# Graph layer: normalised nodes, top-16 edge attention per node, residual output

A Trainium2 kernel in Tile, and a series of changes to it. Each change is traced through the code, then its result is given.

The sizes are N = 12,500 nodes and M = 200,000 edges, so NL = 24, G = 131 groups of up to twelve 128-edge columns, and NB = 25 blocks of up to 512 nodes. The beginning loads `x`, takes row statistics on VectorE, applies Relu on ScalarE and stores the result in the DRAM tile `h_tab`; GpSimd gathers source rows into `hs`, and `m_r` holds each edge's clamped node offset and its square, stored to `m_rows`. The main loop runs from step -2 to `END` = 126: TensorE forms masked scores in PSUM, VectorE finds the top 16, ScalarE takes exponentials, and TensorE sums the weighted rows, which are collected per block, multiplied by the weights and stored. Flags in `any_i` choose a general path under `tc.If` when the edges do not suit the windows. Tile orders the engines by the reads and writes it tracks, by the slots of each tag, and by the manual dependencies the code adds.

## The inputs

The reference program's inputs, by name, type and shape:

~~~text
x: float32 [12500, 128]
src: int32 [200000]
dst: int32 [200000]
edge_weight: float32 [200000]
L0_gnn_W_self: float32 [128, 128]
L0_gnn_W_msg: float32 [128, 128]
L0_gnn_W_Q: float32 [128, 128]
L0_gnn_W_K: float32 [128, 128]
~~~

## The kernel

This version passes the check below.

~~~python
import math
from contextlib import ExitStack
import concourse.bass as bass
import concourse.tile as tile
from concourse import mybir
from concourse.bass import ds
from concourse.masks import make_identity
from concourse._compat import with_exitstack
F32 = mybir.dt.float32
BF16 = mybir.dt.bfloat16
I32 = mybir.dt.int32
U32 = mybir.dt.uint32
U8 = mybir.dt.uint8
AF = mybir.ActivationFunctionType
OP = mybir.AluOpType
AX = mybir.AxisListType
SP = mybir.EngineType.SP
ACT = mybir.EngineType.Activation
PSUM = bass.MemoryType.PSUM
P = 128
TOPK = 16
EPS = 1e-5
NEG = -(2.0 ** 120)
FLOOR = -(2.0 ** 119)
GC = 12
NQ = 4
QC = GC // NQ
QN = P // NQ
SQ = 32
HALO = 64
QE = QC * P
HW = QE + HALO
WB = -(-HW // P)
CPR = 14
GPR = 2
MID = QN // 2 - 1
BIG = 2.0 ** 110
CUT = -(2.0 ** 109)
LOW = -(2.0 ** 126)
RAW = 6
XRUN = 5
HB = 10
QB = 4
TURNED = 6
SG = 2
BN = 512
BT = BN // P
REACH = 64
MQ = REACH + QN // 2
MA = 2 * REACH + QN
def largest_divisor(n, most):
    return max(d for d in range(1, most + 1) if n % d == 0)
def bc(ap, n):
    return ap.unsqueeze(2).to_broadcast([ap.shape[0], ap.shape[1], n])
def upper(ap):
    return ap.bitcast(BF16).rearrange("p (n two) -> p n two", two=2)[:, :, 1]
@with_exitstack
def gnn_layer(
    ctx: ExitStack,
    tc: tile.TileContext,
    x: bass.AP,
    src: bass.AP,
    dst: bass.AP,
    ew: bass.AP,
    w_self: bass.AP,
    w_msg: bass.AP,
    w_q: bass.AP,
    w_k: bass.AP,
    out: bass.AP,
):
    nc = tc.nc
    N, D = x.shape
    (M,) = src.shape
    assert D == P and N >= BN and M < 1 << 24
    NT = -(-N // P)
    LAST = N - (NT - 1) * P
    CH = -(-M // P)
    G = -(-CH // GC)
    U = NQ * G
    NL = N * QE // M
    assert NL * M == N * QE
    NB = -(-N // BN)
    assert (CH - GC * (G - 1)) % QC == 0
    UV = -(-M // QE)
    RW = CPR * P
    RR = -(-CH // CPR)
    RF = M // RW
    REM = M - RF * RW
    assert RR <= P and RF > 1 and (REM == 0 or REM >= P)
    CW = max(GC * (G + 1), RR * CPR)
    DW = GPR * GC * P
    DR = -(-G // GPR)
    DL = HALO + DW + P
    DF = M // DW
    DK = DF if M > DF * DW else DF - 1
    NW = GPR * NQ
    assert DR <= P and DK > 1 and DK * DW + P <= M and DK == DR - 1
    RG = 4
    assert DR * GPR % RG == 0
    const = ctx.enter_context(tc.tile_pool(name="const", bufs=1))
    dram = ctx.enter_context(tc.tile_pool(name="dram", bufs=1, space=bass.MemoryType.DRAM))
    psum = ctx.enter_context(tc.tile_pool(name="psum", bufs=1, space=PSUM))
    h_tab = dram.tile([N, D], F32, name="h_tab")
    m_rows = dram.tile([DR * GPR, NQ * 2 * HW], BF16, name="m_rows")
    h_edges = dram.tile([M, D], F32, name="h_edges")
    def bank(tag, bufs):
        return psum.tile([P, 512], F32, tag=tag, bufs=bufs, name=tag)
    ident = const.tile([P, P], F32, name="ident")
    ones = const.tile([P, 1], F32, name="ones")
    nvec = const.tile([P, 1], F32, name="nvec")
    nmod = const.tile([P, 1], F32, name="nmod")
    apart = const.tile([2 * NQ + 1, P], BF16, name="apart")
    rels = [const.tile([2 * NQ + 1, RG * HW], BF16, name=f"rels{i}") for i in range(2)]
    qh = [const.tile([P, NQ * QN], F32, name=f"qh{i}") for i in range(QB)]
    wt = [const.tile([P, WB * P], F32, name=f"wt{i}") for i in range(3)]
    wT = [const.tile([P, WB * P], F32, name=f"wT{i}") for i in range(2)]
    acc = psum.tile([P, 4, P], F32, name="acc")
    a_qk = const.tile([P, P], F32, name="a_qk")
    wselfT = const.tile([P, P], F32, name="wselfT")
    wmsgT = const.tile([P, P], F32, name="wmsgT")
    idx_all = const.tile([P, CW], I32, name="idx_all")
    dec_all = const.tile([P, CW], F32, name="dec_all")
    row_i = const.tile([1, U], I32, name="row_i")
    any_i = const.tile([1, 1], I32, name="any_i")
    uns = const.tile([1, 1], F32, name="uns")
    rows_pool = ctx.enter_context(tc.tile_pool(name="rows", bufs=1))
    own = [min(GC, CH - GC * g) for g in range(G)]
    T = [{} for _ in range(G)]
    def gather(g, j0, j1, index, table=h_tab):
        if j0 == 0:
            T[g]["hs"] = rows_pool.tile([P, GC, D], F32, name="hs", bufs=HB)
        for j in range(j0, j1):
            d = nc.gpsimd.indirect_dma_start(
                out=T[g]["hs"][:, j, :], out_offset=None, in_=table[0:N, :],
                in_offset=bass.IndirectOffsetOnAxis(ap=index(j), axis=0))
        return d
    AT_ONCE = 32
    SYNC = mybir.DependencyInfo(mybir.DependencyClass.Sync, mybir.DependencyReason.DATA)
    pe = {}
    def gathers_begun(gs, table):
        for g in gs:
            gather(g, 0, own[g], lambda j: idx_all[:, GC * g + j:GC * g + j + 1], table)
    def mm(*args, **how):
        pe["last"] = nc.tensor.matmul(*args, **how)
    def turn(*args):
        pe["last"] = nc.tensor.transpose(*args)
    def gather_next(g):
        gather(g, 0, own[g], lambda j: idx_all[:, GC * g + j:GC * g + j + 1])
    def row_stats(pool, rows, n, name, between=lambda: None):
        st = pool.tile([rows.shape[0], n, 6], F32, bufs=1, name=f"st{name}")
        for t in range(n):
            if t == 3:
                between()
            nc.vector.bn_stats(st[:, t, :], rows[:, t, :])
        (m0, v0), (m1, v1) = ((st[:, :, k], st[:, :, k + 1]) for k in (1, 4))
        sm = pool.tile([rows.shape[0], n], F32, bufs=1, name=f"sm{name}")
        dm = pool.tile([rows.shape[0], n], F32, bufs=1, name=f"dm{name}")
        rs = pool.tile([rows.shape[0], n], F32, bufs=1, name=f"rs{name}")
        nc.vector.tensor_sub(dm, m0, m1)
        nc.vector.tensor_add(sm, m0, m1)
        nc.vector.scalar_tensor_tensor(dm, dm, D / 4.0, dm, op0=OP.mult, op1=OP.mult)
        nc.vector.tensor_add(rs, v0, v1)
        nc.vector.tensor_add(rs, rs, dm)
        nc.vector.tensor_scalar(rs, rs, 1.0 / D, EPS, op0=OP.mult, op1=OP.add)
        nc.scalar.sqrt(rs, rs)
        return rs, sm
    norms = []
    def normed(rows, n0, n1, rs, sm):
        if n0 == 0:
            nc.vector.reciprocal(rs, rs)
            nc.vector.scalar_tensor_tensor(sm, sm, -0.5, rs, op0=OP.mult, op1=OP.mult)
        for t in range(n0, n1):
            norms.append(nc.scalar.activation(rows[:, t, :], rows[:, t, :], AF.Relu, bias=sm[:, t:t + 1],
                                              scale=rs[:, t:t + 1]))
    def raw_stats(g):
        T[g]["raw"] = row_stats(rows_pool, T[g]["hs"], own[g], f"r{g % 2}")
    def raw_normed(g):
        normed(T[g]["hs"], 0, own[g], *T[g]["raw"])
    B = [{} for _ in range(NB)]
    tiles_of = lambda b: -(-(min(N, BN * (b + 1)) - BN * b) // P)
    def block_loaded(into, table, b):
        n = min(N, BN * (b + 1)) - BN * b
        full = n // P
        if full:
            nc.sync.dma_start(into[:, 0:full, :],
                              table[BN * b:BN * b + P * full, :].rearrange("(t p) d -> p t d", p=P))
        if n > P * full:
            nc.sync.dma_start(into[0:n - P * full, full, :], table[BN * b + P * full:BN * b + n, :])
    def load_h(b, table=h_tab):
        B[b]["hb"] = hb = rows_pool.tile([P, BT, D], F32, name="hb", bufs=2)
        if BN * (b + 1) > N:
            nc.vector.memset(hb, 0.0)
        block_loaded(hb, table, b)
    later = []
    order = ctx.enter_context(ExitStack())
    order.enter_context(tc.manual_schedule())
    HP = largest_divisor(N, P)
    HT = N // HP
    sizes, left = [], HT
    for n in (5, 10, 20, 25, 25, 15):
        sizes.append(min(n, left))
        left -= sizes[-1]
    sizes = [n for n in sizes + [left] if n]
    cuts = [(a, b) for a, b in ((0, HP - HP % 16), (HP - HP % 16, HP)) if a < b]
    by_part = lambda a: a[0:N, :].rearrange("(p t) d -> p t d", t=HT)
    with tc.tile_pool(name="edges", bufs=1) as ep, ExitStack() as stage:
        prep = stage.enter_context(tc.tile_pool(name="prep", bufs=1))
        src_r = ep.tile([RR, RW], I32, name="src_r")
        dst_r = ep.tile([DR, DL], I32, name="dst_r")
        ew_r = src_r.bitcast(F32)
        m_r = ep.tile([DR, NW, 2, HW], BF16, name="m_r")
        b_i = ep.tile([1, U], I32, name="b_i")
        bad = ep.tile([P, 4], F32, name="bad")
        row = ep.tile([1, 2, U + 1], F32, name="row")
        line = ep.tile([1, UV], F32, name="line")
        ws = [ep.tile([P, P], F32, name=f"w{k}_sb") for k in range(4)]
        def sixteens(a, b):
            m = b - (b - a) % 16
            return [(p, q) for p, q in ((a, m), (m, b)) if p < q]
        def load_rows(t, a):
            for p0, p1 in sixteens(0, RF):
                nc.sync.dma_start(t[p0:p1, 0:RW], a[p0 * RW:p1 * RW].rearrange("(p c) -> p c", c=RW))
            if REM:
                nc.sync.dma_start(t[RF:RF + 1, 0:REM], a[RF * RW:M].rearrange("(p c) -> p c", p=1))
                nc.sync.dma_start(t[RF:RF + 1, REM:RW], a[0:RW - REM].rearrange("(p c) -> p c", p=1))
        def to_columns(rows, lo, put):
            for j0 in range(0, CPR, 4):
                j1 = min(j0 + 4, CPR)
                pt = bank("t", 2)
                for j in range(j0, j1):
                    nc.tensor.transpose(pt[:, (j - j0) * RR:(j - j0 + 1) * RR],
                                        rows[:, lo + j * P:lo + (j + 1) * P], ident[0:RR, 0:RR])
                put(lambda t: t[:, j0:j1, :],
                    pt[:, 0:(j1 - j0) * RR].rearrange("e (j p) -> e j p", p=RR))
        load_rows(src_r, src)
        nc.sync.dma_start(b_i[:, 1:UV], bass.AP(dst.tensor, dst.offset + QE - 1, [[QE, 1], [QE, UV - 1]]))
        make_identity(nc, ident)
        nc.gpsimd.iota(nvec, pattern=[[0, 1]], base=0, channel_multiplier=1,
                       allow_small_or_imprecise_dtypes=True)
        nc.gpsimd.iota(dst_r, pattern=[[1, DL]], base=1 << 21, channel_multiplier=0)
        nc.gpsimd.memset(dst_r[0:1, 0:HALO], -1)
        nc.gpsimd.iota(line, pattern=[[NL, UV]], base=0, channel_multiplier=0,
                       allow_small_or_imprecise_dtypes=True)
        def load_dst():
            nc.sync.dma_start(dst_r[0:1, HALO:DL], dst[0:DW + P].rearrange("(p c) -> p c", p=1))
            for p0, p1 in sixteens(1, DK):
                nc.sync.dma_start(dst_r[p0:p1, :],
                                  bass.AP(dst.tensor, dst.offset + p0 * DW - HALO, [[DW, p1 - p0], [1, DL]]))
            nc.sync.dma_start(dst_r[DK:DK + 1, 0:HALO + M - DK * DW],
                              dst[DK * DW - HALO:M].rearrange("(p c) -> p c", p=1))
        xs, t = [], 0
        for i, n in enumerate(sizes):
            xg = prep.tile([HP, n, D], F32, name=f"xg{i}")
            for k in range(0, n, XRUN):
                m = min(n, k + XRUN)
                for a, b in cuts:
                    nc.sync.dma_start(xg[a:b, k:m, :], by_part(x)[a:b, t + k:t + m, :])
            xs.append((t, n, xg))
            t += n
            if i == 2:
                load_h(0, x)
            if i == 3:
                load_dst()
        for t, w in zip(ws, (w_q, w_k, w_self, w_msg)):
            nc.sync.dma_start(t, w)
        nc.vector.memset(ones, 1.0)
        for t in rels:
            nc.vector.memset(t, 1.0)
        nc.vector.memset(bad, 0.0)
        nc.vector.memset(row, 0.0)
        nc.vector.memset(row[:, 0, UV:U + 1], float(N))
        nc.vector.memset(dec_all[:, RR * CPR:CW], 0.0)
        src_f = src_r.bitcast(F32)[:, 0:RW]
        nc.vector.tensor_copy(src_f[:, 0:4 * P], src_r[:, 0:4 * P])
        nc.vector.tensor_copy(src_f[:, 4 * P:], src_r[:, 4 * P:RW])
        by_chunk = lambda t: t[:, 0:RR * CPR].rearrange("e (p j) -> e j p", j=CPR)
        to_columns(src_f, 0, lambda at, p: nc.vector.tensor_copy(at(by_chunk(idx_all)), p))
        gathers_begun(range(RAW), x)
        load_rows(ew_r, ew)
        stat = {0: row_stats(prep, xs[0][2], sizes[0], "x0")}
        def finish(i):
            t0, n, xg = xs[i]
            normed(xg, 0, n, *stat[i])
            for a, b in cuts:
                nc.sync.dma_start(by_part(h_tab)[a:b, t0:t0 + n, :], xg[a:b])
        first, count = row[:, 0, 0:U], row[:, 1, 0:U]
        side = ep.tile([P, NQ + 1], F32, name="side")
        lane = ep.tile([P, NQ], F32, name="lane")
        form = ep.tile([P, 2 * NQ + 1], F32, name="form")
        dst_f = dst_r.bitcast(F32)
        near = m_r[:, :, 0, :]
        def lanes_made():
            for t in qh:
                nc.vector.memset(t, 0.0)
            for t in wt:
                nc.vector.memset(t[:, HW:], 0.0)
            nc.vector.memset(side, 0.0)
            for k in range(NQ):
                nc.vector.tensor_scalar(side[:, k:k + 1], nvec, QN * k - 0.5, None, op0=OP.is_gt)
            nc.vector.tensor_sub(lane, side[:, 0:NQ], side[:, 1:NQ + 1])
            nc.vector.tensor_reduce(nmod, side[:, 1:NQ], axis=AX.X, op=OP.add)
            nc.vector.scalar_tensor_tensor(nmod, nmod, -float(QN), nvec, op0=OP.mult, op1=OP.add)
            mid = ep.tile([P, 1], F32, name="mid")
            nc.vector.tensor_scalar(mid, nmod, -float(MID), None, op0=OP.add)
            of_part = form[:, 0:2 * NQ].rearrange("p (k c) -> p k c", c=2)
            nc.vector.tensor_scalar(of_part[:, :, 0], lane, mid, 2.0 * BIG, op0=OP.mult, op1=OP.mult)
            nc.vector.tensor_scalar(of_part[:, :, 1], lane, -BIG, None, op0=OP.mult)
            nc.vector.scalar_tensor_tensor(form[:, 2 * NQ:2 * NQ + 1], mid, -BIG, mid, op0=OP.mult, op1=OP.mult)
        def firsts_made():
            nc.vector.tensor_scalar(row[:, 0, 1:UV], b_i[:, 1:UV], 1.0, None, op0=OP.add)
            nc.vector.tensor_sub(count, row[:, 0, 1:U + 1], first)
            nc.vector.tensor_copy(row_i, first)
            nc.vector.tensor_sub(line, row[:, 0, 0:UV], line)
        def nears_begun():
            nc.vector.tensor_copy(dst_f, dst_r)
            for w in range(NW):
                c = HALO + QE * w
                nc.vector.tensor_scalar(near[:, w, :], dst_f[:, c:c + HW], dst_f[:, c - 1:c], float(MID + 1),
                                        op0=OP.subtract, op1=OP.subtract)
        def nears_made():
            nc.vector.tensor_scalar(near, near, -float(MID + 1), float(MID + 1), op0=OP.max, op1=OP.min)
        ahead = {1: lanes_made, 2: firsts_made}
        def between(i):
            if i in ahead:
                ahead[i]()
            finish(i)
        for i in range(len(xs)):
            if i + 1 < len(xs):
                stat[i + 1] = row_stats(prep, xs[i + 1][2], sizes[i + 1], f"x{i + 1}", lambda: between(i))
            else:
                raw_stats(0)
                finish(i)
        gathers_begun(range(RAW, HB), h_tab)
        block0 = row_stats(rows_pool, B[0]["hb"], BT, "b0")
        raw_stats(1)
        nears_begun()
        nears_made()
        pw = bank("s", 3)
        nc.tensor.matmul(pw[:, 0:P], lhsT=ws[0], rhs=ws[1], start=True, stop=True)
        nc.tensor.transpose(pw[:, P:2 * P], ws[2], ident)
        nc.tensor.transpose(pw[:, 2 * P:3 * P], ws[3], ident)
        raw_normed(0)
        nc.scalar.mul(a_qk, pw[:, 0:P], 1.0 / math.sqrt(D))
        nc.scalar.copy(wselfT, pw[:, P:2 * P])
        nc.scalar.copy(wmsgT, pw[:, 2 * P:3 * P])
        pb = bank("s", 3)
        nc.tensor.transpose(pb[0:2 * NQ + 1, 0:P], form, ident)
        nc.scalar.copy(apart, pb[0:2 * NQ + 1, 0:P])
        normed(B[0]["hb"], 0, BT, *block0)
        raw_normed(1)
        decays = []
        to_columns(ew_r, 0, lambda at, p: decays.append(
            nc.scalar.activation(at(by_chunk(dec_all)), p, AF.Exp, scale=-1.0)))
        nc.scalar.activation(m_r[:, :, 1, :], near, AF.Square)
        nc.sync.dma_start(m_rows.rearrange("(r g) c -> r (g c)", g=GPR), m_r.rearrange("r w k c -> r (w k c)"))
        fell = ep.tile([DR, 1], F32, name="fell")
        drops = src_r.bitcast(BF16)[0:DR, 0:DW]
        nc.vector.scalar_tensor_tensor(drops, dst_f[:, HALO - 1:HALO - 1 + DW], 0.0, dst_f[:, HALO:HALO + DW],
                                       op0=OP.add, op1=OP.is_gt, accum_out=fell)
        spill = ep.tile([DR, NW], F32, name="spill")
        ends_at = lambda c: dst_f[:, c:c + DW - QE + 1:QE]
        c = HALO + QE
        nc.vector.tensor_tensor(spill, ends_at(c - 1), ends_at(c + HALO), op=OP.is_equal)
        nc.vector.tensor_reduce(bad[0:DR, 2:3], spill, axis=AX.X, op=OP.add)
        nc.vector.tensor_copy(bad[0:DR, 1:2], fell)
        flags = ep.tile([1, 4], F32, name="flags")
        nc.vector.tensor_reduce(flags[:, 0:1], count, axis=AX.X, op=OP.max)
        nc.vector.tensor_scalar(flags[:, 0:1], flags[:, 0:1], float(QN - 1), None, op0=OP.is_gt)
        nc.vector.tensor_tensor(line, line, line, op=OP.mult)
        nc.vector.tensor_reduce(flags[:, 1:2], line, axis=AX.X, op=OP.max)
        nc.vector.tensor_scalar(flags[:, 1:2], flags[:, 1:2], (REACH + 0.5) ** 2, None, op0=OP.is_gt)
        nc.vector.tensor_reduce(bad[0:1, 3:4], flags[:, 0:2], axis=AX.X, op=OP.add)
        badc = rows_pool.tile([P, 4], F32, name="badc")
        nc.vector.tensor_copy(badc, bad)
    def all_checked():
        pb = bank("t", 2)
        nc.tensor.matmul(pb[0:1, 0:4], lhsT=ones, rhs=badc, start=True, stop=True)
        total = rows_pool.tile([1, 1], F32, name="total")
        nc.vector.tensor_reduce(total, pb[0:1, 0:4], axis=AX.X, op=OP.add)
        nc.vector.tensor_scalar(any_i, total, 1.0, None, op0=OP.min)
        nc.vector.tensor_scalar(uns, pb[0:1, 1:2], 1.0, None, op0=OP.min)
    later += [all_checked]
    def to_out(pool, po, hT_cols, agg, rden, x_t):
        agn = pool.tile([P, D], F32, name="agn")
        nc.scalar.activation(agn, agg, AF.Copy, scale=rden)
        nc.tensor.transpose(po[:, 0:P], agn, ident)
        aggT = pool.tile([P, P], F32, name="aggT")
        nc.scalar.copy(aggT, po[:, 0:P])
        nc.tensor.matmul(po[:, P:2 * P], lhsT=hT_cols, rhs=wselfT, start=True, stop=False)
        nc.tensor.matmul(po[:, P:2 * P], lhsT=aggT, rhs=wmsgT, start=False, stop=True)
        o = pool.tile([P, D], F32, name="o")
        nc.vector.scalar_tensor_tensor(o, po[:, P:2 * P], 0.0, x_t, op0=OP.max, op1=OP.add)
        return o
    def softmax_rest(pool, v16):
        top = pool.tile([P, 1], F32, name="top")
        nc.vector.tensor_scalar(top, v16[:, 0:1], FLOOR, None, op0=OP.max)
        nm = pool.tile([P, 1], F32, name="nm")
        nc.vector.tensor_scalar(nm, top, -1.0, None, op0=OP.mult)
        e16 = pool.tile([P, TOPK], F32, name="e16")
        den = pool.tile([P, 1], F32, name="den")
        nc.scalar.activation(e16, v16, AF.Exp, bias=nm, accum_out=den)
        rden = pool.tile([P, 1], F32, name="rden")
        nc.vector.tensor_scalar(rden, den, 0.25, None, op0=OP.max)
        nc.vector.reciprocal(rden, rden)
        return top, e16, rden
    with tc.tile_pool(name="win", bufs=2) as win:
        starts = {}
        def behind(d, product):
            if product is not None:
                tc.add_manual_dep(d.ins, product.ins.name, SYNC, reason="behind the last of some products")
        def starts_known(g):
            n = min(SG, G - g)
            valid = min(NQ * n, UV - NQ * g)
            _, found = nc.values_load_multi_w_load_instructions(
                row_i[0:1, NQ * g:NQ * g + valid], engines=[ACT], min_val=0, max_val=N,
                skip_runtime_bounds_check_because="nodes' numbers")
            for k, st in enumerate(found):
                starts[NQ * g + k] = st
        def at_window(u, base, cols):
            st = nc.s_assert_within(starts[u] - base, 0, cols - QN, skip_runtime_bounds_check_because="told by line")
            return ds(st, QN)
        windows = lambda g: own[g] // QC
        def h_turned(b):
            B[b]["ph"] = po = bank("o", 2)
            for t in range(tiles_of(b)):
                turn(po[:, t * P:(t + 1) * P], B[b]["hb"][:, t, :], ident)
        def h_out(b):
            n = tiles_of(b) * P
            B[b]["hT"] = win.tile([P, BN], F32, name="hT", bufs=4)
            nc.scalar.copy(B[b]["hT"][:, 0:n], B[b]["ph"][:, 0:n])
        def q_made(b):
            n = tiles_of(b) * P
            B[b]["pq"] = po = bank("o", 2)
            mm(po[:, 0:n], lhsT=a_qk, rhs=B[b]["hT"][:, 0:n], start=True, stop=True)
        def q_window(b):
            if "q" not in B[b]:
                B[b]["q"] = win.tile([P, MQ + BN + MQ], F32, name="qw", bufs=4)
            return B[b]["q"]
        def q_out(b):
            n = tiles_of(b) * P
            po = B[b]["pq"]
            nc.scalar.copy(q_window(b)[:, MQ:MQ + n], po[:, 0:n])
            if b:
                nc.scalar.copy(q_window(b - 1)[:, MQ + BN:], po[:, 0:MQ])
            if b + 1 < NB:
                nc.scalar.copy(q_window(b + 1)[:, 0:MQ], po[:, BN - MQ:BN])
        def placed(g):
            if g % SG == 0:
                starts_known(g)
            for h in range(windows(g)):
                u = NQ * g + h
                b = (NL * u + QN // 2) // BN
                d = nc.scalar.copy(qh[g % QB][:, QN * h:QN * (h + 1)],
                                   B[b]["q"][:, at_window(u, BN * b - MQ, MQ + BN + MQ)])
                if h == 0 and g >= QB:
                    behind(d, T[g - QB]["scored"])
            T[g]["placed"] = d
        def load_rels(g):
            if g % RG == 0:
                d = nc.sync.dma_start(rels[g // RG % 2][0:2 * NQ, :].rearrange("k (g c) -> k g c", g=RG),
                                  m_rows[g:g + RG, :].rearrange("g (k c) -> k g c", k=2 * NQ))
                if g >= 2 * RG:
                    behind(d, T[g - RG - 1]["scored"])
        def scaled(g, *js):
            for j in js:
                if j == 0:
                    T[g]["hd"] = win.tile([P, GC, D], F32, name="hd", bufs=2)
                if j < own[g]:
                    T[g]["scaled", j] = nc.scalar.activation(T[g]["hd"][:, j, :], T[g]["hs"][:, j, :], AF.Copy,
                                                             scale=dec_all[:, GC * g + j:GC * g + j + 1])
        def turned_begun(g):
            if "hdT" not in T[g]:
                T[g]["hdT"] = win.tile([P, GC * P + HALO], F32, name="hdT", bufs=4)
                if g == G - 1:
                    nc.vector.memset(T[g]["hdT"][:, own[g] * P:own[g] * P + HALO], 0.0)
        def edges_turned(g, *ks):
            turned_begun(g)
            into = T[g]["hdT"][:, 0:GC * P].rearrange("p (c e) -> p c e", e=P)
            for k in ks:
                a, b = SQ * (k // 4), SQ * (k % 4)
                T[g]["turned"] = nc.vector.transpose(into[b:b + SQ, :, a:a + SQ], T[g]["hd"][a:a + SQ, :, b:b + SQ])
        def edges_by_turns(g, c):
            n = min(4, own[g] - c)
            if n > 0:
                turned_begun(g)
                pt = bank("t", 2)
                for j in range(n):
                    turn(pt[:, j * P:(j + 1) * P], T[g]["hd"][:, c + j, :], ident)
                    if j == 0:
                        behind(pe["last"], T[g]["scaled", c + n - 1])
                out = nc.vector.tensor_copy if c == 0 else nc.scalar.copy
                T[g]["turned"] = out(T[g]["hdT"][:, c * P:(c + n) * P], pt[:, 0:n * P])
        def edges_over(g):
            if g:
                T[g - 1]["over"] = nc.scalar.copy(T[g - 1]["hdT"][:, GC * P:], T[g]["hdT"][:, 0:HALO])
        def scores(g, *hs):
            if 0 in hs:
                T[g]["ps"] = bank("s", 3)
            ps = T[g]["ps"]
            for h in hs:
                if h == 0:
                    mm(ps[:, 0:HW], lhsT=apart, rhs=rels[g // RG % 2][:, HW * (g % RG):HW * (g % RG + 1)],
                       start=True, stop=True)
                    for what in ("placed", "turned"):
                        behind(pe["last"], T[g].get(what))
                    if NQ - 1 in hs:
                        behind(pe["last"], T[g].get("over"))
                if h < windows(g):
                    mm(ps[QN * h:QN * (h + 1), 0:HW], lhsT=qh[g % QB][:, QN * h:QN * (h + 1)],
                       rhs=T[g]["hdT"][:, QE * h:QE * h + HW], start=False, stop=True, skip_group_check=True)
                    T[g]["scored"] = pe["last"]
        def searched(g, between=lambda: None):
            best_begun(g)
            first_out(g)
            exps(g)
            between()
            second(g)
            second_out(g)
            weights(g)
            one_over_sum(g)
            shares(g)
        def best_begun(g):
            ps = T[g]["ps"][:, 0:HW]
            T[g]["v16"] = v16 = win.tile([P, TOPK], F32, name="v16")
            T[g]["nm"] = nm = win.tile([P, 1], F32, name="nm")
            nc.vector.max(v16[:, 0:8], ps)
            nc.vector.tensor_scalar(nm, v16[:, 0:1], CUT, -1.0, op0=OP.max, op1=OP.mult)
        def first_out(g):
            T[g]["rest"] = rest = win.tile([P, HW], F32, name="rest")
            nc.vector.match_replace(rest, T[g]["v16"][:, 0:8], T[g]["ps"][:, 0:HW], LOW)
        def second(g):
            nc.vector.max(T[g]["v16"][:, 8:16], T[g]["rest"])
        def second_out(g):
            nc.vector.match_replace(T[g]["rest"], T[g]["v16"][:, 8:16], T[g]["rest"], LOW)
        def exps(g):
            ps = T[g]["ps"][:, 0:HW]
            nc.scalar.activation(ps, ps, AF.Exp, bias=T[g]["nm"])
        def weights(g):
            T[g]["den"] = den = win.tile([P, 1], F32, name="den")
            nc.vector.scalar_tensor_tensor(wt[g % 3][:, 0:HW], T[g]["rest"], LOW, T[g]["ps"][:, 0:HW],
                                           op0=OP.is_equal, op1=OP.mult, accum_out=den)
        def one_over_sum(g):
            T[g]["rden"] = rden = win.tile([P, 1], F32, name="rden")
            nc.vector.tensor_scalar(rden, T[g]["den"], 0.25, None, op0=OP.max)
            nc.vector.reciprocal(rden, rden)
        def shares(g):
            T[g]["diag"] = win.tile([P, P], F32, name="diag")
            nc.scalar.activation(T[g]["diag"], ident, AF.Copy, scale=T[g]["rden"])
        def weights_turned(g):
            T[g]["pw"] = pw = bank("t", 2)
            for k in range(WB):
                mm(pw[:, k * P:(k + 1) * P], lhsT=wt[g % 3][:, k * P:(k + 1) * P], rhs=T[g]["diag"],
                   start=True, stop=True)
        def weights_out(g):
            nc.scalar.copy(wT[g % 2], T[g]["pw"])
        def sums(g):
            T[g]["pa"] = pa = acc[:, g % 4, :]
            for h in reversed(range(windows(g))):
                over = QC * (h + 1) < own[g] or g + 1 < G
                for k in range(QC + over):
                    j, n = QC * h + k, P if k < QC else HALO
                    rows = T[g]["hs"][0:n, j, :] if j < own[g] else T[g + 1]["hs"][0:n, 0, :]
                    mm(pa[:, QN * h:QN * (h + 1)], lhsT=rows, rhs=wT[g % 2][0:n, k * P + QN * h:k * P + QN * (h + 1)],
                       start=(k == 0), stop=(k == QC + over - 1))
            T[g]["summed"] = pe["last"]
            if HB <= g + HB < G:
                gather_next(g + HB)
        def sums_out(g):
            for h in range(windows(g)):
                u = NQ * g + h
                for b in range(NB):
                    if BN * b - REACH - QN < NL * u < BN * (b + 1) + REACH:
                        if "sum" not in B[b]:
                            B[b]["sum"] = win.tile([P, MA + BN + MA], F32, name="sum", bufs=3)
                            if b == NB - 1:
                                nc.vector.memset(B[b]["sum"], 0.0)
                        d = nc.scalar.copy(B[b]["sum"][:, at_window(u, BN * b - MA, MA + BN + MA)],
                                       T[g]["pa"][:, QN * h:QN * (h + 1)])
                        if h == 0:
                            behind(d, T[g]["summed"])
        def load_x(b):
            B[b]["x"] = xb = win.tile([P, BT, D], F32, name="xb")
            if BN * (b + 1) > N:
                nc.vector.memset(xb, 0.0)
            block_loaded(xb, x, b)
        def products(b):
            B[b]["po"] = po = bank("o", 2)
            for t in range(tiles_of(b)):
                c = slice(t * P, (t + 1) * P)
                mm(po[:, c], lhsT=B[b]["hT"][:, c], rhs=wselfT, start=True, stop=False)
                mm(po[:, c], lhsT=B[b]["sum"][:, MA + t * P:MA + (t + 1) * P], rhs=wmsgT, start=False, stop=True)
        def output(b):
            n = tiles_of(b)
            B[b]["o"] = o = win.tile([P, BT, D], F32, name="o")
            nc.vector.scalar_tensor_tensor(o[:, 0:n, :], B[b]["po"][:, 0:n * P].rearrange("p (t d) -> p t d", d=D), 0.0,
                                           B[b]["x"][:, 0:n, :], op0=OP.max, op1=OP.add)
        def store(b):
            o = B[b]["stored"] = B[b]["o"]
            n = min(N, BN * (b + 1)) - BN * b
            full = n // P
            if full:
                nc.sync.dma_start(out[BN * b:BN * b + P * full, :].rearrange("(t p) d -> p t d", p=P), o[:, 0:full, :])
            if n > P * full:
                nc.sync.dma_start(out[BN * b + P * full:BN * b + n, :], o[0:n - P * full, full, :])
        def at(g, stage, *args):
            if 0 <= g < G:
                stage(g, *args)
        need_q = [-(-(BN * b - REACH - QN + 1 - NL * (NQ - 1)) // (NL * NQ)) for b in range(NB)]
        full_at = [min(G, -(-(BN * (b + 1) + REACH) // (NL * NQ))) - 1 for b in range(NB)]
        def blocks(stage, when, i):
            for b in range(NB):
                if when[b] == i:
                    stage(b)
        load_rels(0)
        h_turned(0)
        h_out(0)
        q_made(0)
        q_out(0)
        for b in range(1, NB):
            if need_q[b] < 6:
                load_h(b)
        END = G - 5
        lags = ((0, (0, 0, 1)), (8, (1, 0, 1)), (16, (1, 1, 1)), (24, (2, 1, 2)), (32, (2, 2, 2)),
                (END - 10, (1, 2, 2)), (END - 7, (1, 1, 1)), (END - 4, (0, 1, 1)), (END - 2, (0, 0, 1)))
        done = {"scores": [], "search": [], "sums": [], "out": []}
        def due(stage, before, i, lag):
            n = len(done[stage])
            while n < len(done[before]) and done[before][n] <= i - lag:
                done[stage].append(i)
                yield n
                n += 1
        def some_sums(i, lag):
            for g in due("sums", "search", i, lag):
                weights_out(g)
                sums(g)
        for i in range(-2, END + 1):
            ls, lq, lo = [l for k, l in lags if k <= max(i, 0)][-1]
            by_pe = i + 1 >= G - TURNED
            if i + 2 >= RG:
                at(i + 2, load_rels)
            blocks(load_h, [None] + need_q[1:], i + 8)
            for b in range(NB):
                if "o" in B[b] and "stored" not in B[b]:
                    store(b)
            some_sums(i - 1, lq - 1)
            for g in due("out", "sums", i, lo):
                sums_out(g)
            blocks(h_out, [None] + need_q[1:], i + 4)
            blocks(q_out, [None] + need_q[1:], i + 2)
            at(i, placed)
            if by_pe:
                for c in (0, 4, 8):
                    edges_by_turns(i + 1, c)
                edges_over(i + 1)
            for g in range(len(done["scores"]), i + by_pe):
                scores(g, *range(NQ))
                done["scores"].append(i)
            turns = list(range(16)) if i + 1 >= 0 and not by_pe else []
            rows = list(range(GC))
            def edges(n):
                if turns:
                    edges_turned(i + 1, *turns[0:n])
                    del turns[0:n]
            def scale(n):
                scaled(i + 2, *rows[0:n])
                del rows[0:n]
            scale(2)
            if ls == 0:
                edges(4)
                scale(3)
            for g in due("search", "scores", i, ls):
                searched(g, lambda: edges(2))
                scale(4)
                weights_turned(g)
            edges(6)
            scale(4)
            if lq == 0:
                some_sums(i, 0)
            edges(16)
            scale(GC)
            if i + 1 > 0 and not by_pe:
                edges_over(i + 1)
            blocks(h_turned, [None] + need_q[1:], i + 6)
            blocks(q_made, [None] + need_q[1:], i + 4)
            for b in range(NB):
                if "po" in B[b] and "o" not in B[b] and B[b]["made"] <= i - lo:
                    output(b)
                if "po" not in B[b] and full_at[b] < len(done["out"]):
                    load_x(b)
                    products(b)
                    B[b]["made"] = i
            if 0 <= i + 3 - 2 and i + 3 < RAW and i + 3 >= 2:
                raw_stats(i + 3)
                raw_normed(i + 3)
            if i > 0 and later:
                later.pop(0)()
        def written(g):
            for b in range(NB):
                if full_at[b] <= g:
                    for key, stage in (("x", load_x), ("po", products), ("o", output), ("stored", store)):
                        if key not in B[b]:
                            stage(b)
        for b in range(NB):
            for key, stage in (("hb", load_h), ("ph", h_turned), ("hT", h_out), ("pq", q_made), ("done", q_out)):
                if b and need_q[b] > END + {"hb": 8, "ph": 6, "hT": 4, "pq": 4, "done": 2}[key]:
                    stage(b)
        for b in range(NB - 2, NB):
            if "x" not in B[b]:
                load_x(b)
        a, b, c, e = range(G - 4, G)
        for g in (c, e):
            if g % RG == 0:
                load_rels(g)
        for g in range(len(done["out"]), a):
            sums_out(g)
        written(a - 1)
        for g in (a, b):
            placed(g)
        for k in (0, 4, 8):
            edges_by_turns(b, k)
        edges_over(b)
        scores(a, *range(NQ))
        scaled(c, 0, 1, 2, 3)
        searched(a)
        placed(c)
        weights_turned(a)
        weights_out(a)
        edges_by_turns(c, 0)
        edges_over(c)
        sums(a)
        scores(b, *range(NQ))
        scaled(c, 4, 5, 6, 7)
        searched(b)
        edges_by_turns(c, 4)
        weights_turned(b)
        weights_out(b)
        sums_out(a)
        written(a)
        scaled(c, 8, 9, 10, 11)
        placed(e)
        sums(b)
        edges_by_turns(c, 8)
        scaled(e, *range(GC))
        edges_by_turns(e, 0)
        edges_over(e)
        scores(c, *range(NQ))
        scores(e, *range(NQ))
        sums_out(b)
        searched(c)
        searched(e)
        weights_turned(c)
        weights_out(c)
        written(b)
        weights_turned(e)
        weights_out(e)
        sums(c)
        sums(e)
        sums_out(c)
        written(c)
        sums_out(e)
        written(e)
    assert not later
    order.close()
    GR = 4
    GP = largest_divisor(M // GR, P)
    GE = GR * GP
    NCHUNK = M // GE
    NB = NT + 1
    assert NCHUNK * GE == M and NB <= P
    with tc.tile_pool(name="gen", bufs=1) as gen, tc.If(nc.values_load(
            any_i[0:1, 0:1], min_val=0, max_val=1,
            skip_runtime_bounds_check_because="0 or 1") > 0):
        iot = gen.tile([P, TOPK + GE], F32, name="iot")
        nc.gpsimd.iota(iot, pattern=[[1, TOPK + GE]], base=0, channel_multiplier=0,
                       allow_small_or_imprecise_dtypes=True)
        cand = gen.tile([P, TOPK + GE], F32, name="cand")
        csrc = gen.tile([P, TOPK + GE], F32, name="csrc")
        v16 = gen.tile([P, TOPK], F32, name="v16g")
        gT = gen.tile([P, P], F32, name="gTg")
        hTt = gen.tile([P, P], F32, name="hTt")
        nid_t = gen.tile([P, 1], F32, name="nid_t")
        rows_i = gen.tile([1, 3, NT], I32, name="rows_i")
        nid_g = gen.tile([P, NT], F32, name="nid_g")
        nc.gpsimd.iota(nid_g, pattern=[[P, NT]], base=0, channel_multiplier=1,
                       allow_small_or_imprecise_dtypes=True)
        nc.vector.tensor_scalar(nid_g[:, NT - 1:NT], nid_g[:, NT - 1:NT], float(LAST - P), None, op0=OP.add)
        nc.gpsimd.iota(rows_i[:, 0, :], pattern=[[P, NT]], base=0, channel_multiplier=0)
        nc.gpsimd.iota(rows_i[:, 0, NT - 1:NT], pattern=[[0, 1]], base=N - P, channel_multiplier=0)
        CP = largest_divisor(M, P)
        all_i = gen.tile([CP, M // CP], I32, name="gall_i")
        nc.sync.dma_start(all_i, dst.rearrange("(p c) -> p c", p=CP))
        all_f = gen.tile([CP, M // CP], F32, name="gall_f")
        nc.vector.tensor_copy(all_f, all_i)
        less = all_i.bitcast(F32)
        count = gen.tile([CP, NB], F32, name="gcount")
        for b in range(NB):
            nc.vector.tensor_scalar(less, all_f, float(P * b), None, op0=OP.is_lt)
            nc.vector.tensor_reduce(count[:, b:b + 1], less, axis=AX.X, op=OP.add)
        pb = bank("s", 3)
        nc.tensor.matmul(pb[0:1, 0:NB], lhsT=ones[0:CP, :], rhs=count, start=True, stop=True)
        row = gen.tile([1, 4, NT + 1], F32, name="grow")
        lo, hi, clo, chi = row[:, 0, 0:NT], row[:, 0, 1:NB], row[:, 1, 0:NT], row[:, 2, 0:NT]
        spread = row[:, 3, 0:1]
        nc.vector.tensor_copy(row[:, 0, 0:NB], pb[0:1, 0:NB])
        nc.vector.tensor_scalar(spread, uns, float(NCHUNK), 1.0, op0=OP.mult, op1=OP.add)
        nc.vector.tensor_scalar(clo, lo, 1.0 / GE, spread, op0=OP.mult, op1=OP.subtract)
        if NT > 1:
            nc.vector.tensor_copy(row[:, 1, NT - 1:NT], row[:, 1, NT - 2:NT - 1])
        nc.vector.tensor_scalar(clo, clo, 0.0, None, op0=OP.max)
        nc.vector.tensor_scalar(chi, hi, 1.0 / GE, spread, op0=OP.mult, op1=OP.add)
        nc.vector.tensor_scalar(chi, chi, float(NCHUNK), None, op0=OP.min)
        nc.vector.tensor_copy(rows_i[:, 1, :], clo)
        nc.vector.tensor_copy(rows_i[:, 2, :], chi)
        def named_rows(put, numbers, n):
            for e in range(0, n, AT_ONCE):
                f = min(e + AT_ONCE, n)
                _, found = nc.values_load_multi_w_load_instructions(
                    numbers[0:1, e:f], engines=[SP], min_val=0, max_val=N - 1,
                    skip_runtime_bounds_check_because="nodes' numbers")
                for k, st in enumerate(found):
                    nc.sync.dma_start(put(e + k), h_tab[ds(st, 1), :])
        with tc.For_i(0, M // GP, 1) as c:
            e_1 = gen.tile([1, GP], I32, name="ge_1")
            nc.sync.dma_start(e_1, src[ds(c * GP, GP)].rearrange("(o p) -> o p", o=1))
            r_1 = gen.tile([GP, D], F32, name="gr_1")
            named_rows(lambda e: r_1[e:e + 1, :], e_1, GP)
            nc.sync.dma_start(h_edges[ds(c * GP, GP), :], r_1)
        def chunk(k):
            k = nc.s_assert_within(k, 0, NCHUNK - 1,
                                   skip_runtime_bounds_check_because="the loop ends at NCHUNK or before")
            e_w = gen.tile([GR, GP], F32, name="ge_w")
            nc.sync.dma_start(e_w, ew[ds(k * GE, GE)].rearrange("(c p) -> c p", p=GP))
            dstb = gen.tile([P, GE], I32, name="gdstb")
            nc.sync.dma_start(dstb, dst[ds(k * GE, GE)].partition_broadcast(P))
            srcb = gen.tile([P, GE], I32, name="gsrcb")
            nc.sync.dma_start(srcb, src[ds(k * GE, GE)].partition_broadcast(P))
            pe = bank("s", 3)
            nc.tensor.transpose(pe[0:GP, 64:64 + GR], e_w, ident[0:GR, 0:GR])
            dec = gen.tile([GP, GR], F32, name="gdec")
            nc.scalar.activation(dec, pe[0:GP, 64:64 + GR], AF.Exp, scale=-1.0)
            hs = gen.tile([GP, GR, D], F32, name="ghs")
            nc.sync.dma_start(hs, h_edges[ds(k * GE, GE), :].rearrange("(c p) d -> p c d", p=GP))
            pt = bank("t", 2)
            for c in range(GR):
                nc.scalar.activation(hs[:, c, :], hs[:, c, :], AF.Copy, scale=dec[:, c:c + 1])
                nc.tensor.transpose(pt[:, c * GP:(c + 1) * GP], hs[:, c, :], ident[0:GP, 0:GP])
            hdT = gen.tile([P, GE], F32, name="ghdT")
            nc.scalar.copy(hdT, pt[:, 0:GE])
            ps = bank("o", 2)
            nc.tensor.matmul(ps[:, 0:GE], lhsT=gT, rhs=hdT, start=True, stop=True)
            mask = gen.tile([P, GE], BF16, name="gmask")
            nc.vector.tensor_scalar(mask, dstb, nid_t, NEG, op0=OP.not_equal, op1=OP.mult)
            nc.vector.tensor_add(cand[:, TOPK:], ps[:, 0:GE], mask)
            nc.vector.tensor_copy(csrc[:, TOPK:], srcb)
            at = gen.tile([P, TOPK], U32, name="gat")
            rest = gen.tile([P, TOPK + GE], F32, name="grest")
            nc.vector.max(v16[:, 0:8], cand)
            nc.vector.max_index(at[:, 0:8], v16[:, 0:8], cand)
            nc.vector.match_replace(rest, v16[:, 0:8], cand, NEG)
            nc.vector.max(v16[:, 8:16], rest)
            nc.vector.max_index(at[:, 8:16], v16[:, 8:16], rest)
            at_f = gen.tile([P, TOPK], F32, name="gat_f")
            nc.vector.tensor_copy(at_f, at)
            new = gen.tile([P, TOPK], F32, name="gnew")
            for j in range(TOPK):
                nc.vector.scalar_tensor_tensor(rest, iot, at_f[:, j:j + 1], csrc, op0=OP.is_equal,
                                               op1=OP.mult, accum_out=new[:, j:j + 1])
            nc.vector.tensor_copy(cand[:, 0:TOPK], v16)
            nc.vector.tensor_copy(csrc[:, 0:TOPK], new)
        def known(field, T, most, engines=None):
            more = {} if engines is None else {"engines": engines}
            return nc.values_load(rows_i[0:1, field, ds(T, 1)], min_val=0, max_val=most,
                                  skip_runtime_bounds_check_because="clamped above", **more)
        with tc.For_i(0, NT, 1) as T:
            n0 = known(0, T, N - P)
            nc.vector.tensor_copy(nid_t, nid_g[:, ds(T, 1)])
            h_r = gen.tile([P, D], F32, name="gh_r")
            nc.sync.dma_start(h_r, h_tab[ds(n0, P), :])
            x_t = gen.tile([P, D], F32, name="gx_t")
            nc.sync.dma_start(x_t, x[ds(n0, P), :])
            pg = bank("s", 3)
            nc.tensor.transpose(pg[:, 0:P], h_r, ident)
            nc.scalar.copy(hTt, pg[:, 0:P])
            pg = bank("s", 3)
            nc.tensor.matmul(pg[:, 0:P], lhsT=a_qk, rhs=hTt, start=True, stop=True)
            nc.scalar.copy(gT, pg[:, 0:P])
            nc.vector.memset(cand[:, 0:TOPK], NEG)
            nc.vector.memset(csrc[:, 0:TOPK], 0.0)
            with tc.For_i(known(1, T, NCHUNK), known(2, T, NCHUNK), 1) as k:
                chunk(k)
            _, e16, rden = softmax_rest(gen, cand[:, 0:TOPK])
            agg = gen.tile([P, D], F32, name="gagg")
            nc.vector.memset(agg, 0.0)
            with tc.For_i(0, TOPK, 1) as j:
                pick = gen.tile([P, 2], F32, name="gpick")
                nc.vector.tensor_copy(pick[:, 0:1], csrc[:, ds(j, 1)])
                nc.vector.tensor_copy(pick[:, 1:2], e16[:, ds(j, 1)])
                pj = bank("s", 3)
                nc.tensor.transpose(pj[0:1, 0:P], pick[:, 0:1], ident)
                idx = gen.tile([1, P], I32, name="gidx16")
                nc.vector.tensor_copy(idx, pj[0:1, 0:P])
                hj = gen.tile([P, D], F32, name="ghj")
                named_rows(lambda e: hj[e:e + 1, :], idx, P)
                nc.vector.scalar_tensor_tensor(agg, hj, pick[:, 1:2], agg, op0=OP.mult, op1=OP.add)
            o = to_out(gen, bank("t", 2), hTt, agg, rden, x_t)
            nc.sync.dma_start(out[ds(n0, P), :], o)
_INS = ["x", "src", "dst", "edge_weight", "L0_gnn_W_self", "L0_gnn_W_msg", "L0_gnn_W_Q", "L0_gnn_W_K"]
def kernel(**inputs):
    import numpy as _np
    import concourse.bacc as _bacc
    import concourse.tile as _tile
    from concourse import mybir as _mybir
    from concourse.bass_utils import run_bass_kernel_spmd as _run
    nc = _bacc.Bacc("TRN2", target_bir_lowering=False, num_devices=1)
    arrays, args = {}, []
    for name in _INS:
        a = _np.ascontiguousarray(inputs[name])
        arrays[f"in_{name}_dram"] = a
        args.append(nc.dram_tensor(f"in_{name}_dram", a.shape, _mybir.dt.from_np(a.dtype), kind="ExternalInput").ap())
    shape = arrays["in_x_dram"].shape
    args.append(nc.dram_tensor("out_0_dram", shape, F32, kind="ExternalOutput").ap())
    with _tile.TileContext(nc) as tc:
        gnn_layer(tc, *args)
    r = _run(nc, [arrays], core_ids=[0])
    return r.results[0]["out_0_dram"]
~~~

## The check

Each version is built for the chip and then run in the instruction-level simulator with its race detector on. The run must end, and the outputs must be finite and agree with the reference within bounds. A version can fail by a data race (a PSUM bank conflict among them), a semaphore race, a deadlock, NaN or inf, wrong values, a read of memory that it has not written, or a refusal by the build. The simulator fills memory that was never written with NaN and refuses most reads of bytes that still belong to an earlier tile. Tile gives a tile its slot at its first write; tiles of one tag take their slots in the order in which the code first writes them, while other ready work may be reordered; a deadlock over slots is found when the kernel is built.

## Change 1, to the kernel above

~~~diff
--- before.py
+++ after.py
@@ -796,7 +796,7 @@
         for b in range(NB):
             nc.vector.tensor_scalar(less, all_f, float(P * b), None, op0=OP.is_lt)
             nc.vector.tensor_reduce(count[:, b:b + 1], less, axis=AX.X, op=OP.add)
-        pb = bank("s", 3)
+        pb = bank("m", 2)
         nc.tensor.matmul(pb[0:1, 0:NB], lhsT=ones[0:CP, :], rhs=count, start=True, stop=True)
         row = gen.tile([1, 4, NT + 1], F32, name="grow")
         lo, hi, clo, chi = row[:, 0, 0:NT], row[:, 0, 1:NB], row[:, 1, 0:NT], row[:, 2, 0:NT]
@@ -834,7 +834,7 @@
             nc.sync.dma_start(dstb, dst[ds(k * GE, GE)].partition_broadcast(P))
             srcb = gen.tile([P, GE], I32, name="gsrcb")
             nc.sync.dma_start(srcb, src[ds(k * GE, GE)].partition_broadcast(P))
-            pe = bank("s", 3)
+            pe = bank("m", 2)
             nc.tensor.transpose(pe[0:GP, 64:64 + GR], e_w, ident[0:GR, 0:GR])
             dec = gen.tile([GP, GR], F32, name="gdec")
             nc.scalar.activation(dec, pe[0:GP, 64:64 + GR], AF.Exp, scale=-1.0)
~~~

The change moves the count matmul's `pb` and the `pe` tile in `chunk` from PSUM tag `s` to a new tag `m` with two buffers. Two things are to be checked: whether the banks of `acc` and of tags `s`, `t`, `o` and `m` together fit in PSUM's eight, and whether each read of `pb` and `pe` takes only columns that TensorE wrote in that tile.

`acc` is `[P, 4, P]` in F32, 4 × 128 × 4 = 2,048 bytes per partition, which is one bank. `bank(tag, bufs)` makes `[P, 512]` F32 tiles, also 2,048 bytes, so each buffer of a tag costs one bank. Tag `s` keeps three buffers, because `pw`, `scores` and the fallback's `pg` and `pj` still ask for `bank("s", 3)`. Tags `t` and `o` have two each. That makes 1 + 3 + 2 + 2 = 8, and the Trainium skill's page "PSUM — Partial Sum Buffer" gives eight banks of 2 KiB per partition. Tag `m` adds two, so the pool `psum` needs ten. The two uses stand under `tc.If`, but their code is built whatever `any_i` holds.

The count matmul writes `pb[0:1, 0:NB]`, and the copy into `row` reads just those columns. The transpose writes `pe[0:GP, 64:64 + GR]`, and the `Exp` reads the same slice. The reads are in order; the pool, two banks over, cannot be placed.

Verdict: the build refuses it.

Result: the version was refused by the build.

~~~text
ValueError: Not enough space for pool "psum" with 20 kb per partition, max_allocated=0 in MemoryType.PSUM. There was 8 banks left
  Pool allocated at kernel.py:102
  line 923, in kernel: gnn_layer(tc, *args)
~~~

## Change 2, to the kernel above

~~~diff
--- before.py
+++ after.py
@@ -351,8 +351,6 @@
         decays = []
         to_columns(ew_r, 0, lambda at, p: decays.append(
             nc.scalar.activation(at(by_chunk(dec_all)), p, AF.Exp, scale=-1.0)))
-        nc.scalar.activation(m_r[:, :, 1, :], near, AF.Square)
-        nc.sync.dma_start(m_rows.rearrange("(r g) c -> r (g c)", g=GPR), m_r.rearrange("r w k c -> r (w k c)"))
         fell = ep.tile([DR, 1], F32, name="fell")
         drops = src_r.bitcast(BF16)[0:DR, 0:DW]
         nc.vector.scalar_tensor_tensor(drops, dst_f[:, HALO - 1:HALO - 1 + DW], 0.0, dst_f[:, HALO:HALO + DW],
~~~

The change removes the `AF.Square` activation that fills the second half of `m_r` and the DMA that stores `m_r` into `m_rows`. Two things are to be checked: whether each half of `m_r` has all the writers and readers it needs, and whether every byte of `m_rows` that `load_rels` reads into `rels` has been written by then.

`near` is `m_r[:, :, 0, :]`. `nears_begun` writes it and `nears_made` clamps it in place, both on VectorE. Its other readers were the square and the store, and both are gone. `m_r[:, :, 1, :]` loses its only writer, and the store, its only reader, goes with it. No instruction is left that reads an unwritten byte of `m_r`.

`m_rows` is a DRAM tile of `DR * GPR` = 132 rows of 4 × 2 × 448 = 3,584 elements. The store of `m_r` was the only line with `m_rows` as destination. Besides the line that allocates it, only the DMA in `load_rels` still names it. `load_rels(0)` stands ahead of the main loop and copies `m_rows[0:4, :]` into rows 0 to 7 of `rels[0]`, over the ones from `nc.vector.memset(t, 1.0)`. There is no write to wait for, so this DMA reads four rows that hold nothing but the simulator's NaN fill. On a chip it would bring in whatever the DRAM held, and `scores` would multiply those bytes by `apart`.

Verdict: it produces NaN or inf.

Result: the version produced NaN or inf.

~~~text
NonfiniteError: m_rows_64 has 14336 nan elements, 100%
~~~

## Change 3, to the kernel above

~~~diff
--- before.py
+++ after.py
@@ -137,9 +137,13 @@
     AT_ONCE = 32
     SYNC = mybir.DependencyInfo(mybir.DependencyClass.Sync, mybir.DependencyReason.DATA)
     pe = {}
-    def gathers_begun(gs, table):
-        for g in gs:
-            gather(g, 0, own[g], lambda j: idx_all[:, GC * g + j:GC * g + j + 1], table)
+    begun = [(g, j) for g in range(HB) for j in range(own[g])]
+    def gathers_begun(n, behind=None):
+        for _ in range(n):
+            g, j = begun.pop(0)
+            d = gather(g, j, j + 1, lambda j: idx_all[:, GC * g + j:GC * g + j + 1], x if g < RAW else h_tab)
+            if behind is not None:
+                tc.add_manual_dep(d.ins, behind.ins.name, SYNC, reason="behind a step of the beginning")
     def mm(*args, **how):
         pe["last"] = nc.tensor.matmul(*args, **how)
     def turn(*args):
@@ -172,6 +176,9 @@
         for t in range(n0, n1):
             norms.append(nc.scalar.activation(rows[:, t, :], rows[:, t, :], AF.Relu, bias=sm[:, t:t + 1],
                                               scale=rs[:, t:t + 1]))
+            n = len(norms)
+            if 9 <= n <= HT and n % 3 == 0:
+                gathers_begun(1, norms[-1])
     def raw_stats(g):
         T[g]["raw"] = row_stats(rows_pool, T[g]["hs"], own[g], f"r{g % 2}")
     def raw_normed(g):
@@ -275,7 +282,7 @@
         nc.vector.tensor_copy(src_f[:, 4 * P:], src_r[:, 4 * P:RW])
         by_chunk = lambda t: t[:, 0:RR * CPR].rearrange("e (p j) -> e j p", j=CPR)
         to_columns(src_f, 0, lambda at, p: nc.vector.tensor_copy(at(by_chunk(idx_all)), p))
-        gathers_begun(range(RAW), x)
+        gathers_begun(12)
         load_rows(ew_r, ew)
         stat = {0: row_stats(prep, xs[0][2], sizes[0], "x0")}
         def finish(i):
@@ -319,7 +326,7 @@
                                         op0=OP.subtract, op1=OP.subtract)
         def nears_made():
             nc.vector.tensor_scalar(near, near, -float(MID + 1), float(MID + 1), op0=OP.max, op1=OP.min)
-        ahead = {1: lanes_made, 2: firsts_made}
+        ahead = {1: lanes_made, 2: firsts_made, 3: nears_begun, 4: nears_made}
         def between(i):
             if i in ahead:
                 ahead[i]()
@@ -330,11 +337,11 @@
             else:
                 raw_stats(0)
                 finish(i)
-        gathers_begun(range(RAW, HB), h_tab)
+        gathers_begun(len(begun), norms[-1])
         block0 = row_stats(rows_pool, B[0]["hb"], BT, "b0")
         raw_stats(1)
-        nears_begun()
-        nears_made()
+        nc.scalar.activation(m_r[:, :, 1, :], near, AF.Square)
+        nc.sync.dma_start(m_rows.rearrange("(r g) c -> r (g c)", g=GPR), m_r.rearrange("r w k c -> r (w k c)"))
         pw = bank("s", 3)
         nc.tensor.matmul(pw[:, 0:P], lhsT=ws[0], rhs=ws[1], start=True, stop=True)
         nc.tensor.transpose(pw[:, P:2 * P], ws[2], ident)
@@ -351,8 +358,6 @@
         decays = []
         to_columns(ew_r, 0, lambda at, p: decays.append(
             nc.scalar.activation(at(by_chunk(dec_all)), p, AF.Exp, scale=-1.0)))
-        nc.scalar.activation(m_r[:, :, 1, :], near, AF.Square)
-        nc.sync.dma_start(m_rows.rearrange("(r g) c -> r (g c)", g=GPR), m_r.rearrange("r w k c -> r (w k c)"))
         fell = ep.tile([DR, 1], F32, name="fell")
         drops = src_r.bitcast(BF16)[0:DR, 0:DW]
         nc.vector.scalar_tensor_tensor(drops, dst_f[:, HALO - 1:HALO - 1 + DW], 0.0, dst_f[:, HALO:HALO + DW],
~~~

The change issues the first gathers singly, some tied to steps of `normed`, and moves `nears_begun`, `nears_made`, the square and the `m_rows` store earlier. Two things are to be checked: whether every gather in `begun` is issued with the right table, before its rows are read and without a cycle of waits, and whether `between` reaches steps 3 and 4, completing `near` before the square.

`begun` lists 10 groups of 12, 120 pairs. `gathers_begun(12)` takes group 0 from `x`, tied to nothing. HT is 100, so the test in `normed` holds for n = 9, 12, ..., 99: 31 gathers, ending in group 3. The last call takes the other 77. Groups 6 to 9, which read `h_tab`, are among those, below every `finish`, so Tile orders them after its stores. Ten `hs` tiles have `bufs=HB` = 10 slots. `raw_stats(0)`, which stands ahead of the last `finish`, needs only group 0. `raw_stats(1)` needs group 1, tied to norms 9 to 42. Each tie points back to an earlier Relu, and none of the first 100 reads a gathered row, so no circle forms.

The sizes 5, 10, 20, 25, 25, 15 give six entries in `xs`. `between(i)` is called for i = 0 to 4, at `t == 3` of sets of ten or more rows. Step 3 computes `near` from the `dst_r` that `load_dst` filled, and step 4 clamps it. Each runs once; the square and the store stand after the loop and wait on those writes.

Verdict: it passes the check.

Result: the version passed the check.

## Change 4, to the kernel above

~~~diff
--- before.py
+++ after.py
@@ -319,7 +319,7 @@
                                         op0=OP.subtract, op1=OP.subtract)
         def nears_made():
             nc.vector.tensor_scalar(near, near, -float(MID + 1), float(MID + 1), op0=OP.max, op1=OP.min)
-        ahead = {1: lanes_made, 2: firsts_made}
+        ahead = {1: lanes_made, 2: firsts_made, 3: nears_begun, 4: nears_made}
         def between(i):
             if i in ahead:
                 ahead[i]()
~~~

The change adds `nears_begun` and `nears_made` to `ahead` at steps 3 and 4 and keeps the two calls after the loop. Two things are to be checked: whether `dst_r` holds integer node numbers whenever `nears_begun` copies it into its own view `dst_f`, and whether `near` holds clamped differences of true node numbers when the square and the `m_rows` store read it.

`dst_f` is `dst_r.bitcast(F32)`, the same bytes. `xs` has six entries, so `between` reaches steps 3 and 4. At step 3 `nc.vector.tensor_copy(dst_f, dst_r)` turns integers into floats in place, and at step 4 `near` is clamped. After the loop `nears_begun()` runs again. `dst_r` is still typed I32, so the copy now takes float bit patterns for integers: node 5 is 0x40A00000, or 1,084,227,584, and node 6 is 0x40C00000, or 1,086,324,736.

The second pass overwrites `near` before the square and the store read it. For nodes 5 and 6 it holds 2,097,152 - 16, clamped to 16, where 1 - 16 = -15 is right. Below 12,500 two neighbouring nodes differ by at least 1,024 in their patterns, so every edge of a later node gets 16. Only the lane with `mid` = 16, the last of each window's 32, matches that; the other lanes see their edges pushed down by `BIG` or more. `drops` and `spill` test order and equality, which the patterns keep, so they raise no new flag. The wrong masks go through `rels` into `scores` and the output.

Verdict: it gives wrong values.

Result: the version gave wrong values.

~~~text
output 0 (12500, 128): relative error 2.472e-01 (under 2e-2 is asked for); farthest at (10651, 48): -0.639640748500824 for 0.9961771965026855
~~~

## Change 5, on top of change 3

~~~diff
--- before.py
+++ after.py
@@ -326,7 +326,7 @@
                                         op0=OP.subtract, op1=OP.subtract)
         def nears_made():
             nc.vector.tensor_scalar(near, near, -float(MID + 1), float(MID + 1), op0=OP.max, op1=OP.min)
-        ahead = {1: lanes_made, 2: firsts_made, 3: nears_begun, 4: nears_made}
+        ahead = {1: lanes_made, 2: firsts_made}
         def between(i):
             if i in ahead:
                 ahead[i]()
~~~

The change takes `nears_begun` and `nears_made` out of `ahead`, leaving `lanes_made` and `firsts_made` there. Two things are to be checked: whether `near` in `m_r` is written before the `AF.Square` activation and the `m_rows` store read it, and whether `dst_f` holds node numbers converted to float when `drops` and `spill` compare its entries.

In the version it starts from, `ahead` holds the only calls of `nears_begun` and `nears_made`; after the loop stand the `AF.Square` activation and the `m_rows` store. With `ahead = {1: lanes_made, 2: firsts_made}` both functions are defined and never called. Every write of `near` is inside them, and `m_r` has no memset. The square therefore reads 8 × 448 elements in each of 66 partitions of `m_r` that nothing has written. A chip would square stale SBUF bytes and build wrong masks.

The conversion `nc.vector.tensor_copy(dst_f, dst_r)` is lost as well, so `drops` and `spill` compare raw integers as float patterns, and the halo's -1 is a NaN pattern. This second fault comes later. `drops` overwrites `src_r`, so it waits for the transposes of `ew_r`. These use four `t` tiles in two slots, and the third needs the first `Exp`. ScalarE is strict FIFO by the Trainium skill's page "PSUM — Partial Sum Buffer", and the code gives it the square before that `Exp`.

Verdict: it reads memory that it has not written, or goes out of bounds.

Result: the version read memory that it had not written, or went out of bounds.

~~~text
RuntimeError: Attempt to read data for sbuf tensor m_r_104 (id: 32) accessed memory that's uninitialized
~~~

## Change 6, on top of change 3

~~~diff
--- before.py
+++ after.py
@@ -644,9 +644,8 @@
             if i + 2 >= RG:
                 at(i + 2, load_rels)
             blocks(load_h, [None] + need_q[1:], i + 8)
-            for b in range(NB):
-                if "o" in B[b] and "stored" not in B[b]:
-                    store(b)
+            blocks(load_x, full_at, i - 5)
+            blocks(store, full_at, i - 10)
             some_sums(i - 1, lq - 1)
             for g in due("out", "sums", i, lo):
                 sums_out(g)
@@ -709,8 +708,8 @@
             for key, stage in (("hb", load_h), ("ph", h_turned), ("hT", h_out), ("pq", q_made), ("done", q_out)):
                 if b and need_q[b] > END + {"hb": 8, "ph": 6, "hT": 4, "pq": 4, "done": 2}[key]:
                     stage(b)
-        for b in range(NB - 2, NB):
-            if "x" not in B[b]:
+        for b in range(NB):
+            if full_at[b] > END - 5:
                 load_x(b)
         a, b, c, e = range(G - 4, G)
         for g in (c, e):
~~~

The change issues `load_x` and `store` in the loop at fixed distances after `full_at`, and makes the later `load_x` depend on `full_at` alone. Two things are to be checked: whether each `load_x`, repeats included, gets one of the two `xb` slots without waiting on an `output` ordered after it, and whether `B[b]["o"]` exists when `store` runs for block `b`.

Write f for `full_at[b]`: 5, 11, 16, 21, and so on to 112, 117, 123, 128, 130. In the loop `load_x(b)` runs at step f + 5, up to block 21, and also beside `products(b)`, up to block 22. By `lags`, `products` falls between f + 2 and f + 6 and `output` between f + 3 and f + 8. In the loop a block's first load always follows the `output` before it; the closest pair is `output(20)` at step 119 and `load_x(21)` at 120. No block loads more than twice, so the tile two loads back belongs to an earlier block with its `output` already written, and one of the two slots comes free. After the loop blocks 22, 23 and 24 exceed `END - 5` = 121. Block 22's repeat takes a slot left by block 21's tiles, and blocks 23 and 24 take those of block 22's tile read by `output(22)` at 126 and of block 22's unread repeat, in whichever order they come free.

`store(b)` runs at f + 10, past the block's `output`. Blocks 0 to 20 fit, the last at 122. In the loop each `output(b)` from block 2 on stands at least four steps after the store of block b - 2, whose `o` slot it takes. `written(a - 1)` stores blocks 21 and 22, whose `o` exists. For 23 and 24 `written` calls `output` before `store`.

Verdict: it passes the check.

Result: the version passed the check.

## Change 7, on top of change 3

~~~diff
--- before.py
+++ after.py
@@ -709,8 +709,8 @@
             for key, stage in (("hb", load_h), ("ph", h_turned), ("hT", h_out), ("pq", q_made), ("done", q_out)):
                 if b and need_q[b] > END + {"hb": 8, "ph": 6, "hT": 4, "pq": 4, "done": 2}[key]:
                     stage(b)
-        for b in range(NB - 2, NB):
-            if "x" not in B[b]:
+        for b in range(NB):
+            if full_at[b] > END - 5:
                 load_x(b)
         a, b, c, e = range(G - 4, G)
         for g in (c, e):
@@ -801,7 +801,7 @@
         for b in range(NB):
             nc.vector.tensor_scalar(less, all_f, float(P * b), None, op0=OP.is_lt)
             nc.vector.tensor_reduce(count[:, b:b + 1], less, axis=AX.X, op=OP.add)
-        pb = bank("s", 3)
+        pb = bank("m", 2)
         nc.tensor.matmul(pb[0:1, 0:NB], lhsT=ones[0:CP, :], rhs=count, start=True, stop=True)
         row = gen.tile([1, 4, NT + 1], F32, name="grow")
         lo, hi, clo, chi = row[:, 0, 0:NT], row[:, 0, 1:NB], row[:, 1, 0:NT], row[:, 2, 0:NT]
~~~

The change selects the `load_x` calls after the loop by `full_at` alone and gives the fallback's count matmul its own PSUM tag `m` with two buffers. Two things are to be checked: whether `acc` and tags `s`, `t`, `o` and `m` together fit in PSUM's eight banks, and whether those `load_x` calls get `xb` slots without waiting on an `output` ordered after them.

`acc` holds 4 × 128 F32 values per partition, 2,048 bytes, one bank. Each `bank` tile is 512 F32 values, one bank per buffer. Tag `s` still needs its three buffers for `pw`, `scores`, `pe` in `chunk`, `pg` and `pj`; `t` and `o` need two each. The sum without `m` is 1 + 3 + 2 + 2 = 8, all the banks that the Trainium skill's page "PSUM — Partial Sum Buffer" gives a partition. `bank("m", 2)` adds two for one matmul, so `psum` asks for ten banks of 2 KiB out of eight. The fallback under `tc.If` belongs to the same build, so its tag counts even when the branch is not taken.

`END - 5` is 121, and `full_at` is 123, 128 and 130 for blocks 22, 23 and 24. Block 22 was loaded at step 125 and its `output` stands at 126. Its repeat takes block 21's slot, read at 121; blocks 23 and 24 take those of block 22's first tile and of the repeat, which nothing reads, in whichever order they come free. No load waits on a later `output`, so the ten banks decide.

Verdict: the build refuses it.

Result: the version was refused by the build.

~~~text
ValueError: Not enough space for pool "psum" with 20 kb per partition, max_allocated=0 in MemoryType.PSUM. There was 8 banks left
  Pool allocated at kernel.py:102
  line 928, in kernel: gnn_layer(tc, *args)
~~~
